# PSUM bank assignment and TensorE drain waits in the attention pipeline's tail of a fused attention and mixture-of-experts block

A Trainium2 kernel in raw Bass, reviewed for correctness before it was run.

## The reference

~~~python
import numpy as np
import jax
import jax.numpy as jnp
def _softmax(x, axis=-1):
    return jax.nn.softmax(x, axis=axis)
def _gelu(x):
    return jax.nn.gelu(x, approximate=True)
def _silu(x):
    return jax.nn.silu(x)
def _sigmoid(x):
    return jax.nn.sigmoid(x)
def _layernorm(x, axis=-1, eps=1e-05):
    m = jnp.mean(x, axis=axis, keepdims=True)
    v = jnp.var(x, axis=axis, keepdims=True)
    return (x - m) / jnp.sqrt(v + eps)
def _scatter_add(tgt, idx, src, axis=0):
    return tgt.at[idx].add(src)
def _segment_sum(src, seg, n):
    return jax.ops.segment_sum(src, seg, n)
kernel_name = 'mk_metaformer_d1_conv_nhwc256_r4_55d271'
def setup_inputs(seed: int=0):
    np.random.seed(seed)
    _w = jnp.asarray
    def _rec_inputs():
        import jax
        import jax.numpy as jnp
        _gk = jax.random.key(seed)
        x = 7.22e-05 + 1 * jax.random.normal(jax.random.fold_in(_gk, 1), (1, 16, 128, 64), jnp.float32)
        return x
    x = _rec_inputs()
    def _L0_conv_setup():
        import jax, jax.numpy as jnp
        import numpy as np
        N_DIMS = 64
        N_HEADS = 8
        DIM_HEAD = 16
        INNER = N_HEADS * DIM_HEAD
        EPS = 1e-05
        def _layernorm(x, g, b):
            mean = x.mean(-1, keepdims=True)
            var = ((x - mean) ** 2).mean(-1, keepdims=True)
            return g * (x - mean) / jnp.sqrt(var + EPS) + b
        key = jax.random.key(seed)
        ks = jax.random.split(key, 8)
        b, h, w, d = (1, 16, 128, N_DIMS)
        x = jax.random.normal(ks[0], (b, h, w, d), dtype=jnp.float32)
        s_in = 1.0 / np.sqrt(d)
        s_inner = 1.0 / np.sqrt(INNER)
        return {'x': x, 'ln_g': jnp.ones((d,), jnp.float32), 'ln_b': jnp.zeros((d,), jnp.float32), 'Wq': jax.random.normal(ks[1], (d, INNER), jnp.float32) * s_in, 'Wkv': jax.random.normal(ks[2], (d, 2 * INNER), jnp.float32) * s_in, 'Wg': jax.random.normal(ks[3], (d, INNER), jnp.float32) * 0.02, 'bg': jnp.ones((INNER,), jnp.float32), 'Wo': jax.random.normal(ks[4], (INNER, d), jnp.float32) * s_inner, 'bo': jnp.zeros((d,), jnp.float32)}
    _L0_conv_all = _L0_conv_setup()
    _L0_conv_in = {k: v for k, v in _L0_conv_all.items() if k in ('ln_g', 'ln_b', 'Wq', 'Wkv', 'Wg', 'bg', 'Wo', 'bo')}
    del _L0_conv_all
    def _L0_ffn_setup():
        import math
        import jax, jax.numpy as jnp
        import numpy as np
        CAPACITY_FACTOR = 1.25
        TOP_K = 2
        LN_EPS = 1e-05
        def _layer_norm(x, gamma, beta):
            mu = jnp.mean(x, axis=-1, keepdims=True)
            var = jnp.var(x, axis=-1, keepdims=True)
            return (x - mu) * jax.lax.rsqrt(var + LN_EPS) * gamma + beta
        key = jax.random.key(seed)
        ks = jax.random.split(key, 4)
        B, S, D, F, E = (8, 1024, 64, 128, 8)
        x = jax.random.normal(ks[0], (B, S, D), dtype=jnp.float32)
        Wr = jax.random.normal(ks[1], (D, E), dtype=jnp.float32) / np.sqrt(D)
        br = jnp.zeros((E,), jnp.float32)
        W1 = jax.random.normal(ks[2], (E, D, F), dtype=jnp.float32) / np.sqrt(D)
        b1 = jnp.zeros((E, F), jnp.float32)
        W2 = jax.random.normal(ks[3], (E, F, D), dtype=jnp.float32) / np.sqrt(F)
        b2 = jnp.zeros((E, D), jnp.float32)
        gamma = jnp.ones((D,), jnp.float32)
        beta = jnp.zeros((D,), jnp.float32)
        return {'x': x, 'Wr': Wr, 'br': br, 'W1': W1, 'b1': b1, 'W2': W2, 'b2': b2, 'gamma': gamma, 'beta': beta}
    _L0_ffn_all = _L0_ffn_setup()
    _L0_ffn_in = {k: v for k, v in _L0_ffn_all.items() if k in ('Wr', 'br', 'W1', 'b1', 'W2', 'b2', 'gamma', 'beta')}
    del _L0_ffn_all
    return {'x': x, 'L0_conv_ln_g': _L0_conv_in['ln_g'], 'L0_conv_ln_b': _L0_conv_in['ln_b'], 'L0_conv_Wq': _L0_conv_in['Wq'], 'L0_conv_Wkv': _L0_conv_in['Wkv'], 'L0_conv_Wg': _L0_conv_in['Wg'], 'L0_conv_bg': _L0_conv_in['bg'], 'L0_conv_Wo': _L0_conv_in['Wo'], 'L0_conv_bo': _L0_conv_in['bo'], 'L0_ffn_Wr': _L0_ffn_in['Wr'], 'L0_ffn_br': _L0_ffn_in['br'], 'L0_ffn_W1': _L0_ffn_in['W1'], 'L0_ffn_b1': _L0_ffn_in['b1'], 'L0_ffn_W2': _L0_ffn_in['W2'], 'L0_ffn_b2': _L0_ffn_in['b2'], 'L0_ffn_gamma': _L0_ffn_in['gamma'], 'L0_ffn_beta': _L0_ffn_in['beta']}
def reference(x, L0_conv_ln_g, L0_conv_ln_b, L0_conv_Wq, L0_conv_Wkv, L0_conv_Wg, L0_conv_bg, L0_conv_Wo, L0_conv_bo, L0_ffn_Wr, L0_ffn_br, L0_ffn_W1, L0_ffn_b1, L0_ffn_W2, L0_ffn_b2, L0_ffn_gamma, L0_ffn_beta):
    import jax
    import jax.numpy as jnp
    def _L0_conv_ref(x, ln_g, ln_b, Wq, Wkv, Wg, bg, Wo, bo):
        import jax, jax.numpy as jnp
        import numpy as np
        N_DIMS = 64
        N_HEADS = 8
        DIM_HEAD = 16
        INNER = N_HEADS * DIM_HEAD
        EPS = 1e-05
        def _layernorm(x, g, b):
            mean = x.mean(-1, keepdims=True)
            var = ((x - mean) ** 2).mean(-1, keepdims=True)
            return g * (x - mean) / jnp.sqrt(var + EPS) + b
        b, h, w, d = x.shape
        xn = _layernorm(x, ln_g, ln_b)
        xf = xn.reshape(b * h, w, d)
        q = xf @ Wq
        kv = xf @ Wkv
        k, v = (kv[..., :INNER], kv[..., INNER:])
        def split_heads(t):
            B, n, _ = t.shape
            return t.reshape(B, n, N_HEADS, DIM_HEAD).transpose(0, 2, 1, 3)
        q, k, v = map(split_heads, (q, k, v))
        q = q * DIM_HEAD ** (-0.5)
        dots = jnp.einsum('bhid,bhjd->bhij', q, k)
        dots = dots - jax.lax.stop_gradient(dots.max(axis=-1, keepdims=True))
        attn = jax.nn.softmax(dots, axis=-1)
        out = jnp.einsum('bhij,bhjd->bhid', attn, v)
        out = out.transpose(0, 2, 1, 3).reshape(b * h, w, INNER)
        gates = xf @ Wg + bg
        out = out * jax.nn.sigmoid(gates)
        out = out @ Wo + bo
        return out.reshape(b, h, w, d)
    def _L0_ffn_ref(x, Wr, br, W1, b1, W2, b2, gamma, beta):
        import math
        import jax, jax.numpy as jnp
        import numpy as np
        CAPACITY_FACTOR = 1.25
        TOP_K = 2
        LN_EPS = 1e-05
        def _layer_norm(x, gamma, beta):
            mu = jnp.mean(x, axis=-1, keepdims=True)
            var = jnp.var(x, axis=-1, keepdims=True)
            return (x - mu) * jax.lax.rsqrt(var + LN_EPS) * gamma + beta
        B, S, D = x.shape
        E = Wr.shape[1]
        N = B * S
        K = TOP_K
        logits = jnp.mean(x, axis=1) @ Wr + br
        routing_weights = jax.nn.softmax(logits, axis=-1)
        capacity = float(math.ceil(N * CAPACITY_FACTOR / E))
        expected_loads = routing_weights.sum(axis=0) * (N / B)
        scale = jnp.where(expected_loads > capacity, capacity / expected_loads, 1.0)
        routing_weights = jax.nn.softmax(routing_weights * scale, axis=-1)
        rw_tok = jnp.broadcast_to(routing_weights[:, None, :], (B, S, E)).reshape(N, E)
        top_w, top_i = jax.lax.top_k(rw_tok, K)
        top_w = jax.nn.softmax(top_w, axis=-1)
        xf = x.reshape(N, D)
        h = jax.nn.gelu(jnp.einsum('nd,edf->enf', xf, W1) + b1[:, None, :], approximate=False)
        y = jnp.einsum('enf,efd->end', h, W2) + b2[:, None, :]
        w_dense = jnp.zeros((N, E), x.dtype).at[jnp.arange(N)[:, None], top_i].add(top_w)
        out = jnp.einsum('ne,end->nd', w_dense, y).reshape(B, S, D)
        out = _layer_norm(out + x, gamma, beta)
        return out
    def _gn(v, G=32, eps=1e-05):
        B_, H_, W_, C_ = v.shape
        g = v.reshape(B_, H_, W_, G, C_ // G)
        m = jnp.mean(g, axis=(1, 2, 4), keepdims=True)
        s = jnp.var(g, axis=(1, 2, 4), keepdims=True)
        return ((g - m) / jnp.sqrt(s + eps)).reshape(v.shape)
    def _ln_c(v, eps=1e-06):
        m = jnp.mean(v, axis=-1, keepdims=True)
        s = jnp.var(v, axis=-1, keepdims=True)
        return (v - m) / jnp.sqrt(s + eps)
    def _ln_t(v, eps=1e-05):
        m = jnp.mean(v, axis=-1, keepdims=True)
        s = jnp.var(v, axis=-1, keepdims=True)
        return (v - m) / jnp.sqrt(s + eps)
    def _to_tokens(v):
        B_, H_, W_, C_ = v.shape
        return v.reshape(B_, H_ * W_, C_)
    def _from_tokens(t, like):
        return t.reshape(like.shape)
    x = x + _L0_conv_ref(_ln_c(x), L0_conv_ln_g, L0_conv_ln_b, L0_conv_Wq, L0_conv_Wkv, L0_conv_Wg, L0_conv_bg, L0_conv_Wo, L0_conv_bo)
    t = _to_tokens(x)
    t = t + _L0_ffn_ref(_ln_t(t), L0_ffn_Wr, L0_ffn_br, L0_ffn_W1, L0_ffn_b1, L0_ffn_W2, L0_ffn_b2, L0_ffn_gamma, L0_ffn_beta)
    x = _from_tokens(t, x)
    return x
_drawn_inputs = setup_inputs
def setup_inputs(seed=0):
    import zlib
    import numpy as np
    out = dict(_drawn_inputs(seed))
    spreads = {'L0_conv_ln_g': (1.0, 0.2),
     'L0_conv_ln_b': (0.0, 0.1),
     'L0_conv_bg': (1.0, 0.6),
     'L0_conv_bo': (0.0, 0.1),
     'L0_ffn_br': (0.0, 0.1),
     'L0_ffn_b1': (0.0, 0.394),
     'L0_ffn_b2': (0.0, 0.1),
     'L0_ffn_gamma': (1.0, 0.2),
     'L0_ffn_beta': (0.0, 0.1)}
    factors = {'L0_conv_Wg': 6.649, 'L0_ffn_Wr': 8.0}
    for name, (base, spread) in spreads.items():
        noise = np.random.default_rng([zlib.crc32(name.encode()), seed]).standard_normal(out[name].shape)
        drawn = base * np.exp(spread * noise) if base else spread * noise
        out[name] = jnp.asarray(drawn.astype(out[name].dtype))
    for name, factor in factors.items():
        out[name] = (out[name] * factor).astype(out[name].dtype)
    return out
~~~

## The kernel before

This version passed the check below.

Parts that the change does not touch are left out, as marked.

~~~python
from contextlib import ExitStack
import concourse.bass as bass
from concourse import mybir
F32 = mybir.dt.float32
F16 = mybir.dt.float16
U32 = mybir.dt.uint32
ALU = mybir.AluOpType
ACT = mybir.ActivationFunctionType
AX = mybir.AxisListType.X
ROWS, TOK, DIM = 16, 128, 64
HEADS, HD = 8, 16
INNER = HEADS * HD
EXPERTS, HID = 8, 128
TOKENS = ROWS * TOK
CHUNK = 4
CHUNKS = ROWS // CHUNK
EPS_OUTER, EPS_LN = 1e-6, 1e-5
CAPACITY = float(-(-TOKENS * 5 // (4 * EXPERTS)))
WSCALE = 64.0
SLOT, STACK = HD, 4 * HD
SHIFT = 3 * HD
QK = HEADS * STACK
STACKS = 2 * QK
VCOLS = 32
V_BUFS = 6
STEPS = ROWS + 9
S1_LATE, Q_LATE, U_LATE, GATED_LATE, OUT_LATE = 2, 3, 4, 5, 6
GROUPS = ((0, 2), (2, 4), (4, 8), (8, 12), (12, 16))
GROUP_LOAD = (0, 0, 1, 2, 2)
LOADS = ((0, 4), (4, 8), (8, 16))
CHUNK_LOAD = (0, 1, 2, 2)
MOMENTS_AT, CENTER_AT, SCALE_AT = (0, 0, 0, 1, 2), (0, 0, 0, 2, 3), (0, 0, 1, 3, 4)
SPLIT_AT, TRANSPOSE_AT = (0, 0, 2, 4, 6), (0, 1, 3, 5, 7)
V_BG, V_BO, V_GAMMA, V_BETA, V_ALL = 0, 128, 192, 256, 320
W_COLS = 4 * INNER
WARM_START, WARM_NORM, WARM_ROUTING = 4, 1, 5
def group_of(s):
    return next(g for g, (first, end) in enumerate(GROUPS) if first <= s < end)
def metaformer_kernel(nc, x, w, vectors, columns, w1, w2, b2, out):
    x_d = x.rearrange("p (s d) -> p s d", d=DIM)
    out_d = out.rearrange("p (s d) -> p s d", d=DIM)
    ctx = ExitStack()
    with ctx:
        def sb(name, shape, dt=F32):
            return ctx.enter_context(nc.sbuf_tensor(name, shape, dt))
        def sem(name):
            return ctx.enter_context(nc.semaphore(name))
        x_all = sb("x_all", [TOK, ROWS, DIM])
# ... lines 49 to 65 left out
        ident = sb("ident", [128, 128])
        ident16 = sb("ident16", [128, 128], F16)
        ones = sb("ones", [128, 128])
        table_warm = sb("table_warm", [TOK, 1])
        neg_half = sb("neg_half", [TOK, ROWS])
        w_hi = sb("w_hi", [2 * DIM, 4 * INNER], F16)
        w_lo = sb("w_lo", [2 * DIM, 4 * INNER], F16)
        stats = sb("stats", [TOK, ROWS, 6])
        stats2 = sb("stats2", [TOK, ROWS, 6])
# ... lines 75 to 77 left out
        x_bo = sb("x_bo", [TOK, ROWS, DIM])
        x_split = sb("x_split", [TOK, ROWS, 2, DIM], F16)
        x_t = sb("x_t", [2 * DIM, ROWS, TOK], F16)
        qkg = sb("qkg", [TOK, 4, 3 * INNER])
        stack = sb("stack", [TOK, 4, STACKS], F16)
        qk_t = sb("qk_t", [128, 4, 2, 4, TOK], F16)
        q2_t = sb("q2_t", [128, 2, 4, TOK], F16)
        v_aug = sb("v_aug", [TOK, V_BUFS, HEADS, VCOLS])
        gate = sb("gate", [TOK, 4, INNER])
# ... lines 87 to 96 left out
        tn = sb("tn", [TOK, ROWS, DIM])
        tn_split = sb("tn_split", [TOK, ROWS, 2, DIM], F16)
        tn_t = sb("tn_t", [2 * DIM, ROWS, TOK], F16)
        tc = sb("tc", [TOK, ROWS, DIM])
        t_beta = sb("t_beta", [TOK, ROWS, DIM])
# ... lines 102 to 114 left out
        b2_sel = sb("b2_sel", [TOK, DIM])
        w1_sel = sb("w1_sel", [2 * DIM, 2, 2, HID], F16)
        w2_sel = sb("w2_sel", [HID, 2, DIM])
        b1_sel = sb("b1_sel", [HID, 2])
        hid = sb("hid", [HID, 2, TOKENS])
        tn_b2 = sb("tn_b2", [TOK, ROWS, DIM])
        z = sb("z", [TOK, ROWS, DIM])
        stats3 = sb("stats3", [TOK, ROWS, 6])
        mv3 = sb("mv3", [TOK, ROWS, 2])
        rstd3 = sb("rstd3", [TOK, ROWS])
        zc = sb("zc", [TOK, ROWS, DIM])
        zn = sb("zn", [TOK, ROWS, DIM])
        zg = sb("zg", [TOK, ROWS, DIM])
        res = sb("res", [TOK, ROWS, DIM])
        B_PROJ, B_TURN, B_S1, B_S2, B_U, B_UT = 0, 1, 2, 4, 6, 7
        single = {b: ctx.enter_context(nc.psum_tensor(f"bank{b}", [128, 512], F32)) for b in (B_PROJ, B_TURN)}
        pairs = {b: ctx.enter_context(nc.psum_tensor(f"banks{b}", [128, 1024], F32)) for b in (B_S1, B_S2)}
        single.update({b: ctx.enter_context(nc.psum_tensor(f"bank{b}", [128, 512], F32)) for b in (B_U, B_UT)})
        bank = [single[i][:, :] if i in single else pairs[i // 2 * 2][:, i % 2 * 512:i % 2 * 512 + 512] for i in range(8)]
        proj_p = bank[B_PROJ][:, :]
        w_p = bank[B_S2][:, :]
        ogt_p = bank[B_TURN][:, 0:TOK]
        tq2_p = bank[B_UT][:, 256:512].bitcast(F16).rearrange("c (p t) -> c p t", p=4)
        s1_p = [bank[B_S1 + a][:, :].rearrange("q (p k) -> q p k", p=4) for a in range(2)]
        s2_p = [bank[B_S2 + a][:, :].rearrange("k (p q) -> k p q", p=4) for a in range(2)]
        s1_both_p = pairs[B_S1][:, :].rearrange("q (a p k) -> q a p k", a=2, p=4)
        s2_both_p = pairs[B_S2][:, :].rearrange("k (a p q) -> k a p q", a=2, p=4)
        u_p = bank[B_U][:, 0:2 * TOK].rearrange("c (a q) -> c a q", a=2)
        ut_p = bank[B_UT][:, 0:2 * TOK].rearrange("q (h c) -> q h c", h=HEADS)
        y_p = bank[B_U][:, 2 * TOK:2 * TOK + DIM]
        x_tp_p = bank[B_TURN][:, 128:384].bitcast(F16).rearrange("c (s t) -> c s t", s=CHUNK)
        tn_tp_p = [bank[B_S1 + c][:, 0:256].bitcast(F16).rearrange("c (s t) -> c s t", s=CHUNK)
                   for c in range(CHUNKS)]
        mean_p = bank[B_TURN][0:DIM, 0:1]
        logits_p = bank[B_PROJ][0:1, 0:EXPERTS]
        shares_p = bank[7][:, 0:2]
        z_p = [bank[c][:, 0:CHUNK * DIM].rearrange("t (s d) -> t s d", s=CHUNK) for c in range(CHUNKS)]
        ld = {n: sem(f"loaded_{n}") for n in ("x0", "x1", "x2", "w", "vectors", "columns", "w1", "w2", "b2")}
        pool_order = sem("pool_order")
        dve_order = sem("dve_order")
        consts = sem("consts")
        ident_ok = sem("ident_ok")
        buffers_ok = sem("buffers_ok")
        fold_ok, w_folded, w_hi_ok, w_lo_ok = sem("fold_ok"), sem("w_folded"), sem("w_hi_ok"), sem("w_lo_ok")
        w1_hi_ok, w1_lo_ok = sem("w1_hi_ok"), sem("w1_lo_ok")
        mv_ok, rstd_ok, centered_ok, xn_ok = sem("mv_ok"), sem("rstd_ok"), sem("centered_ok"), sem("xn_ok")
        x_hi_ok, x_split_ok, x_tp, x_t_ok = sem("x_hi_ok"), sem("x_split_ok"), sem("x_tp"), sem("x_t_ok")
        x_bo_ok = sem("x_bo_ok")
        stats2_ok, mv2_ok, rstd2_ok, tn_ok = sem("stats2_ok"), sem("mv2_ok"), sem("rstd2_ok"), sem("tn_ok")
        tc_ok = sem("tc_ok")
        tn_hi_ok, tn_split_ok, tn_tp, tn_t_ok = sem("tn_hi_ok"), sem("tn_split_ok"), sem("tn_tp"), sem("tn_t_ok")
        proj_done, qkg_ok, proj_copied = sem("proj_done"), sem("qkg_ok"), sem("proj_copied")
        split_ok, gate_ok, tanh_done = sem("split_ok"), sem("gate_ok"), sem("tanh_done")
        stack_turned = [sem("stack_turned_even"), sem("stack_turned_odd")]
        s1_done, max_done = sem("s1_done"), sem("max_done")
        tq2_done, tq2_copied = sem("tq2_done"), sem("tq2_copied")
        s2_done, exp_done = sem("s2_done"), sem("exp_done")
        pv_done, u_copied, ut_done, ut_read = sem("pv_done"), sem("u_copied"), sem("ut_done"), sem("ut_read")
        og_ok, ogt_done, ogt_copied = sem("og_ok"), sem("ogt_done"), sem("ogt_copied")
        wo_done, t_ok = sem("wo_done"), sem("t_ok")
        mean_done, mean_ok, logits_done = sem("mean_done"), sem("mean_ok"), sem("logits_done")
        r_max, r_exp, top_i_ok = sem("r_max"), sem("r_exp"), sem("top_i_ok")
# ... lines 177 to 186 left out
        WIDE = [TOK, CHUNK, DIM]
        def live(s):
            return 0 <= s < ROWS
        def stack_slots(b, q_slot, k_slot):
            return bass.AP(stack, b * STACKS + q_slot * SLOT,
                           [[4 * STACKS, TOK], [QK + (k_slot - q_slot) * SLOT, 2], [STACK, HEADS], [1, HD]])
        def stack_twice(b):
            return bass.AP(stack, b * STACKS, [[4 * STACKS, TOK], [QK + SLOT, 2], [STACK, HEADS], [SLOT, 2], [1, HD]])
        def pair(b, which, p):
            first = which * QK + 2 * STACK * p
            return stack[:, b, first:first + 2 * STACK]
        @block.sync
        def _(sp):
# ... lines 200 to 210 left out
            def turn_stacks(s):
# ... lines 212 to 216 left out
                sp.dma_start(qk_t[:, s % 4].rearrange("c a p t -> c (a p) t"), stack[:, s % 4, :],
                             transpose=True).then_inc(stack_turned[s % 2], 16)
            sp.wait_ge(buffers_ok, 1)
            for s in range(ROWS):
                turn_stacks(s)
# ... lines 222 to 227 left out
        def _(act):
# ... lines 229 to 232 left out
            def high_x(c):
                r = slice(*GROUPS[c])
                act.wait_ge(xn_ok, c + 1)
                nc.scalar.activation(x_split[:, r, 0, :], xn[:, r, :], ACT.Identity, bias=ones[:, 0:1]).then_inc(x_hi_ok, 1)
            def copy_x_t(c):
                act.wait_ge(x_tp, c + 1)
                first, end = GROUPS[c]
                nc.scalar.activation(x_t[:, first:end, :], x_tp_p[:, 0:end - first, :], ACT.Copy).then_inc(x_t_ok, 1)
            def projections(s):
                b = s % 4
# ... lines 243 to 254 left out
                nc.scalar.activation(v_aug[:, s % V_BUFS, :, 0:HD],
                                     proj_p[:, 3 * INNER:4 * INNER].rearrange("t (h c) -> t h c", h=HEADS),
                                     ACT.Copy, scale=1 / WSCALE).then_inc(proj_copied, 1)
            def gates(s):
                b = s % 4
                act.wait_ge(gate_ok, s + 2)
                if s >= 4:
                    act.wait_ge(ut_read, s - 2)
                nc.scalar.activation(th[:, b:b + 2, :], gate[:, b:b + 2, :], ACT.Tanh, scale=0.5).then_inc(tanh_done, 1)
            def probabilities(s):
# ... lines 265 to 268 left out
            def outputs(s):
                b = s % 2
                act.wait_ge(pv_done, s + 1)
                if s >= 2:
                    act.wait_ge(ut_done, s - 1)
                nc.scalar.activation(u_sb[:, b], u_p, ACT.Copy).then_inc(u_copied, 1)
            def gated(s):
                b = s % 2
                act.wait_ge(ogt_done, s + 1)
                if s >= 2:
                    act.wait_ge(wo_done, s - 1)
                nc.scalar.activation(og_t[:, b, :], ogt_p, ACT.Copy).then_inc(ogt_copied, 1)
            def high_t(c):
                r = slice(c * CHUNK, (c + 1) * CHUNK)
# ... lines 283 to 291 left out
            for t in range(STEPS):
# ... lines 293 to 295 left out
                for c in range(1, len(GROUPS)):
                    if t == TRANSPOSE_AT[c]:
                        copy_x_t(c)
                if t == 15:
                    high_t(0)
                if t == 19:
                    high_t(1)
                if live(t):
                    projections(t)
                if live(t - U_LATE):
                    outputs(t - U_LATE)
                if live(t - GATED_LATE):
                    gated(t - GATED_LATE)
                if live(t - 2) and t % 2 == 0:
                    gates(t - 2)
                if live(t - Q_LATE):
                    probabilities(t - Q_LATE)
            copy_tn_t(0)
# ... lines 314 to 327 left out
            for c in range(CHUNKS):
                for j in range(2):
                    n = 2 * c + j
                    act.wait_ge(fc1_done, n + 1)
                    nc.scalar.activation(hid[:, j, c * 512:(c + 1) * 512], bank[n][:, :], ACT.Gelu,
                                         bias=b1_sel[:, j:j + 1], scale=1 / WSCALE).then_inc(gelu_done, 1)
            for c in range(CHUNKS - 1):
                if c < 2:
                    act.wait_ge(zg_pool_ok, c + 1)
                else:
                    act.wait_ge(zg_ok, 1)
                act.wait_ge(rstd3_ok, c + 1)
# ... lines 340 to 346 left out
        def _(dve):
            order = [0]
            def then_next(instruction):
                order[0] += 1
                instruction.then_inc(dve_order, 1)
                dve.wait_ge(dve_order, order[0])
            nc.vector.memset(ones[:, :], 1.0).then_inc(consts, 1)
            nc.vector.memset(neg_half[:, :], -0.5).then_inc(consts, 1)
            def wide(c):
# ... lines 356 to 379 left out
                dve.wait_ge(xn_ok, c + 1)
                dve.wait_ge(x_hi_ok, c + 1)
                nc.vector.scalar_tensor_tensor(out=x_split[:, r, 1, :], in0=xn[:, r, :], scalar=1.0, in1=x_split[:, r, 0, :],
                                               op0=ALU.add, op1=ALU.subtract).then_inc(x_split_ok, 1)
            def fold_norm():
                dve.wait_ge(ld["w"], 16)
                then_next(nc.vector.tensor_scalar(gain[:, :], ln_b, ln_g, 1.0 / DIM, ALU.subtract, ALU.mult))
                dve.wait_ge(ident_ok, 1)
                nc.vector.tensor_scalar(fold[:, :, :], ident[0:DIM, 0:DIM].unsqueeze(1).broadcast_to([DIM, 2, DIM]),
                                        ln_g, gain[:, 0:1], ALU.mult, ALU.add).then_inc(fold_ok, 1)
            def maxima(s):
                b = s % 4
                dve.wait_ge(s1_done, s + 1)
                q = stack[:, b, 0:QK].rearrange("t (p a c) -> t a p c", p=4, a=2)
                nc.vector.tensor_reduce(q[:, :, :, SHIFT], s1_both_p, AX, ALU.max, negate=True).then_inc(max_done, 1)
            def copy_q(s):
                b = s % 2
                dve.wait_ge(tq2_done, s + 1)
                if s >= 2:
                    dve.wait_ge(s2_done, s - 1)
                nc.vector.tensor_copy(q2_t[:, b], tq2_p).then_inc(tq2_copied, 1)
            def gate_outputs(s):
                b = s % 4
                dve.wait_ge(ut_done, s + 1)
                dve.wait_ge(tanh_done, s // 2 + 1)
                if s >= 4:
                    dve.wait_ge(og_ok, s - 3)
                nc.vector.reciprocal(rden[:, b, :], ut_p[:, :, HD])
                nc.vector.scalar_tensor_tensor(out=og1[:, b, :].rearrange("t (h c) -> t h c", h=HEADS),
                                               in0=th[:, b, :].rearrange("t (h c) -> t h c", h=HEADS), scalar=1.0,
                                               in1=ut_p[:, :, 0:HD], op0=ALU.add, op1=ALU.mult).then_inc(ut_read, 1)
            def residual(s):
                dve.wait_ge(wo_done, s + 1)
                dve.wait_ge(x_bo_ok, s // CHUNK + 1)
                nc.vector.tensor_tensor(t_all[:, s, :], y_p, x_bo[:, s, :], ALU.add).then_inc(t_ok, 1)
            def row_stats(s):
                dve.wait_ge(t_ok, s + 1)
                nc.vector.bn_stats(stats2[:, s, :], t_all[:, s, :]).then_inc(stats2_ok, 1)
            def row_moments(s):
                dve.wait_ge(stats2_ok, s + 1)
                nc.vector.bn_aggr(mv2[:, s, :], stats2[:, s, :]).then_inc(mv2_ok, 1)
            def norm_t(c):
                r = slice(c * CHUNK, (c + 1) * CHUNK)
                dve.wait_ge(mv2_ok, (c + 1) * CHUNK)
                nc.vector.tensor_tensor(tc[:, r, :], t_all[:, r, :], mv2[:, r, 0:1].broadcast_to(WIDE),
                                        ALU.subtract).then_inc(tc_ok, 1)
                dve.wait_ge(tc_ok, c + 1)
                dve.wait_ge(rstd2_ok, c + 1)
                nc.vector.tensor_tensor(tn[:, r, :], tc[:, r, :], rstd2[:, r].unsqueeze(2).broadcast_to(WIDE),
                                        ALU.mult).then_inc(tn_ok, 1)
            moments(0)
            center_x(0)
            fold_norm()
            scale_x(0)
            moments(1)
            low_x(0)
            center_x(1)
            dve.wait_ge(w_hi_ok, 1)
            nc.vector.scalar_tensor_tensor(out=w_lo[:, :], in0=w_p, scalar=WSCALE, in1=w_hi[:, :],
                                           op0=ALU.mult, op1=ALU.subtract).then_inc(w_lo_ok, 1)
            scale_x(1)
            for t in range(STEPS):
                for c in range(1, len(GROUPS)):
                    if t == SPLIT_AT[c]:
                        low_x(c)
                for c in range(2, len(GROUPS)):
                    if t == SCALE_AT[c]:
                        scale_x(c)
                for c in range(2, len(GROUPS)):
                    if t == MOMENTS_AT[c]:
                        moments(c)
                for c in range(2, len(GROUPS)):
                    if t == CENTER_AT[c]:
                        center_x(c)
                if t == 1:
                    dve.wait_ge(buffers_ok, 1)
                if live(t - S1_LATE):
                    maxima(t - S1_LATE)
                if live(t - U_LATE):
                    gate_outputs(t - U_LATE)
                if live(t - OUT_LATE):
                    residual(t - OUT_LATE)
                if live(t - S1_LATE):
                    copy_q(t - S1_LATE)
                if live(t - OUT_LATE - 1):
                    row_stats(t - OUT_LATE - 1)
                if live(t - OUT_LATE - 2):
                    row_moments(t - OUT_LATE - 2)
            norm_t(2)
            norm_t(3)
            dve.wait_ge(mean_done, 1)
            nc.vector.tensor_scalar(mean_col[:, :], mean_p, 1.0 / TOKENS, None, ALU.mult).then_inc(mean_ok, 1)
            dve.wait_ge(logits_done, 1)
            nc.vector.tensor_reduce(soft_max[0:1, 0:1], logits_p, AX, ALU.max, negate=True).then_inc(r_max, 1)
            dve.wait_ge(r_exp, 1)
            then_next(nc.vector.reciprocal(soft_inv[0:1, 0:1], soft_sum[0:1, 0:1]))
            then_next(nc.vector.tensor_scalar(capped[0:1, :], soft[0:1, 0, :], soft_inv[0:1, 0:1], CAPACITY / TOKENS,
                                              ALU.mult, ALU.min))
            nc.vector.tensor_reduce(soft_max[0:1, 1:2], capped[0:1, :], AX, ALU.max, negate=True).then_inc(r_max, 1)
            dve.wait_ge(r_exp, 2)
# ... lines 480 to 549 left out
        def _(pool):
# ... lines 551 to 587 left out
            def add_beta(c):
                r = slice(c * CHUNK, (c + 1) * CHUNK)
                pool.wait_ge(ld["vectors"], 16)
                pool.wait_ge(t_ok, (c + 1) * CHUNK)
                nc.gpsimd.tensor_tensor(t_beta[:, r, :], t_all[:, r, :], beta_b.unsqueeze(1).broadcast_to(WIDE),
                                        ALU.add).then_inc(t_beta_ok, 1)
# ... lines 594 to 599 left out
            def low(s):
                b = s % 4
                pool.wait_ge(qkg_ok, s + 1)
                nc.gpsimd.tensor_tensor(stack_slots(b, 2, 0),
                                        qkg[:, b, 0:2 * INNER].rearrange("t (a h c) -> t a h c", a=2, h=HEADS),
                                        stack_slots(b, 0, 1), ALU.subtract).then_inc(split_ok, 1)
            def divide(s):
                b = s % 4
                pool.wait_ge(ut_read, s + 1)
                if s >= 4:
                    pool.wait_ge(ogt_done, s - 3)
# ... lines 611 to 614 left out
            pool.wait_ge(consts, 2)
            nc.gpsimd.affine_select(out=ident[:, :], in_=ones[:, :], compare_op=ALU.is_equal, fill=0.0, base=0,
                                    pattern=[[-1, 128]], channel_multiplier=1).then_inc(ident_ok, 1)
            pool.wait_ge(ident_ok, 1)
            nc.gpsimd.tensor_copy(ident16[:, :], ident[:, :]).then_inc(ident_ok, 1)
            for first in (0, QK):
                v = stack[:, :, first:first + QK].rearrange("t b (h c) -> t b h c", c=STACK)
# ... lines 622 to 625 left out
            then_next(nc.gpsimd.memset(v_aug[:, :, :, HD], 2.0))
            pool.sem_inc(buffers_ok, 1)
            power_x(0)
            power_x(1)
            for t in range(STEPS):
                if t in (3, 6, 8, 10):
                    add_bo((3, 6, 8, 10).index(t))
                for c in range(2):
                    if t == 12 + 4 * c:
                        center_t(c)
                    if t == 13 + 4 * c:
                        power_t(c)
                    if t == 14 + 4 * c:
                        scale_t(c)
                    if t == 15 + 4 * c:
                        low_t(c)
                if live(t):
                    low(t)
                    if t == 0:
                        pool.wait_ge(ld["vectors"], 16)
                    gate_input(t)
                for c in range(2, len(GROUPS)):
                    if t == MOMENTS_AT[c]:
                        power_x(c)
                if live(t - U_LATE):
                    divide(t - U_LATE)
            power_t(2)
            power_t(3)
            low_t(2)
            low_t(3)
            for c in range(CHUNKS):
                add_beta(c)
            pool.wait_ge(top_i_ok, 1)
            expert = [pool.value_load(top_i[0:1, j:j + 1], min_val=0, max_val=EXPERTS - 1) for j in range(2)]
            pool.wait_ge(ld["columns"], 16)
            for j in range(2):
                nc.gpsimd.tensor_copy(b1_sel[:, j:j + 1], b1_t[:, bass.ds(expert[j], 1)]).then_inc(b1_sel_ok, 1)
            pool.wait_ge(ld["b2"], 16)
            for j in range(2):
                last = nc.gpsimd.tensor_copy(b2_pick[:, j, :], b2_b[:, bass.ds(expert[j], 1), :].rearrange("t e d -> t (e d)"))
            then_next(last)
            pool.wait_ge(shares_b_ok, 1)
            for j in range(2):
                last = nc.gpsimd.tensor_scalar(b2_part[:, j, :], b2_pick[:, j, :], shares_b[:, j:j + 1], None, ALU.mult)
            then_next(last)
            then_next(nc.gpsimd.tensor_tensor(b2_sel[:, :], b2_part[:, 0, :], b2_part[:, 1, :], ALU.add))
            for c in range(CHUNKS):
                r = slice(c * CHUNK, (c + 1) * CHUNK)
                nc.gpsimd.tensor_tensor(tn_b2[:, r, :], tn[:, r, :], b2_sel[:, :].unsqueeze(1).broadcast_to(WIDE),
                                        ALU.add).then_inc(tn_b2_ok, 1)
            for c in range(CHUNKS):
                pool.wait_ge(mv3_ok, c + 1)
                power((c * CHUNK, (c + 1) * CHUNK), mv3, rstd3, 1.0, EPS_LN, rstd3_ok)
                if c < 2:
                    r = slice(c * CHUNK, (c + 1) * CHUNK)
                    pool.wait_ge(zc_ok, c + 1)
                    pool.wait_ge(ld["vectors"], 16)
                    nc.gpsimd.tensor_tensor(zg[:, r, :], zc[:, r, :], gamma_b.unsqueeze(1).broadcast_to(WIDE),
                                            ALU.mult).then_inc(zg_pool_ok, 1)
                if 0 < c < CHUNKS - 1:
                    r = slice((c - 1) * CHUNK, c * CHUNK)
                    pool.wait_ge(zn_ok, c)
                    nc.gpsimd.tensor_tensor(res[:, r, :], zn[:, r, :], t_beta[:, r, :], ALU.add).then_inc(res_ok[c - 1], 1)
        @block.tensor
        def _(pe):
            def transpose_x(c):
                pe.wait_ge(x_split_ok, c + 1)
                if c > 0:
                    pe.wait_ge(x_t_ok, c)
                if TRANSPOSE_AT[c] > GATED_LATE:
                    pe.wait_ge(ogt_copied, TRANSPOSE_AT[c] - GATED_LATE)
                first, end = GROUPS[c]
                for i in range(end - first):
                    last = nc.tensor.transpose(x_tp_p[:, i, :], x_split[:, first + i].rearrange("t l d -> t (l d)"),
                                               ident16[:, :])
                last.then_inc(x_tp, 1)
            def project(s):
                pe.wait_ge(x_t_ok, group_of(s) + 1)
                if s > 0:
                    pe.wait_ge(proj_copied, s)
                if s == 0:
                    pe.wait_ge(w_hi_ok, 1)
                nc.tensor.matmul(proj_p, x_t[:, s, :], w_hi[:, :], start=True, stop=False)
                if s == 0:
                    pe.wait_ge(w_lo_ok, 1)
                nc.tensor.matmul(proj_p, x_t[:, s, :], w_lo[:, :], start=False, stop=True).then_inc(proj_done, 1)
            def scores(s):
                b = s % 4
                pe.wait_ge(stack_turned[s % 2], 16 * (s // 2 + 1))
                if s > 0:
                    pe.wait_ge(max_done, s)
                for p in range(4):
                    for a in range(2):
                        r = slice(64 * a, 64 * a + SHIFT)
                        last = nc.tensor.matmul(s1_p[a][:, p, :], qk_t[r, b, 0, p, :], qk_t[r, b, 1, p, :],
                                                start=True, stop=True)
                last.then_inc(s1_done, 1)
            def transpose_q(s):
                b = s % 4
                pe.wait_ge(max_done, s + 1)
                if s > 0:
                    pe.wait_ge(tq2_copied, s)
                if s > 1:
                    pe.wait_ge(ut_read, s - 1)
                for p in range(4):
                    last = nc.tensor.transpose(tq2_p[:, p, :], pair(b, 0, p), ident16[:, :])
                last.then_inc(tq2_done, 1)
            def shifted_scores(s):
                b = s % 2
                pe.wait_ge(tq2_copied, s + 1)
                if s > 0:
                    pe.wait_ge(exp_done, s)
                for p in range(4):
                    for a in range(2):
                        r = slice(64 * a, 64 * a + STACK)
                        last = nc.tensor.matmul(s2_p[a][:, p, :], qk_t[r, s % 4, 1, p, :], q2_t[r, b, p, :],
                                                start=True, stop=True)
                last.then_inc(s2_done, 1)
            def values(s):
                b = s % V_BUFS
                pe.wait_ge(exp_done, s + 1)
                pe.wait_ge(proj_copied, s + 1)
                if s > 0:
                    pe.wait_ge(u_copied, s)
                if s > 2:
                    pe.wait_ge(t_ok, s - 2)
                for a in range(2):
                    for p in range(4):
                        last = nc.tensor.matmul(u_p[32 * p:32 * p + 32, a, :], v_aug[:, b, 2 * p + a, :],
                                                prob[:, s % 2, a, p, :], start=True, stop=True)
                last.then_inc(pv_done, 1)
            def transpose_outputs(s):
                pe.wait_ge(u_copied, s + 1)
                pe.wait_ge(tq2_copied, min(s + 2, ROWS))
                if s == ROWS - 1:
                    pe.wait_ge(ut_read, s)
                for a in range(2):
                    last = nc.tensor.transpose(ut_p.rearrange("q (p a) c -> q p a c", a=2)[:, :, a, :],
                                               u_sb[:, s % 2, a, :], ident[:, :])
                last.then_inc(ut_done, 1)
            def transpose_gated(s):
                pe.wait_ge(og_ok, s + 1)
                pe.wait_ge(x_t_ok, sum(at <= s + GATED_LATE for at in TRANSPOSE_AT))
                if s > 0:
                    pe.wait_ge(ogt_copied, s)
                nc.tensor.transpose(ogt_p, og[:, s % 4, :], ident[:, :]).then_inc(ogt_done, 1)
            def project_out(s):
                if s == 0:
                    pe.wait_ge(ld["columns"], 16)
                pe.wait_ge(ogt_copied, s + 1)
                pe.wait_ge(u_copied, min(s + 3, ROWS))
                if s > 0:
                    pe.wait_ge(t_ok, s)
                nc.tensor.matmul(y_p, og_t[:, s % 2, :], wo, start=True, stop=True).then_inc(wo_done, 1)
            def sum_tokens(c):
                pe.wait_ge(tc_ok, c + 1)
                pe.wait_ge(rstd2_ok, c + 1)
                for s in range(c * CHUNK, (c + 1) * CHUNK):
                    last = nc.tensor.matmul(mean_p, tc[:, s, :], rstd2[:, s:s + 1], start=s == 0, stop=s == ROWS - 1)
                if c == CHUNKS - 1:
                    last.then_inc(mean_done, 1)
            def transpose_tn(c):
                pe.wait_ge(tn_split_ok, c + 1)
                if c < 2:
                    pe.wait_ge(max_done, ROWS)
                else:
                    pe.wait_ge(exp_done, ROWS)
                for i in range(CHUNK):
                    last = nc.tensor.transpose(tn_tp_p[c][:, i, :],
                                               tn_split[:, c * CHUNK + i].rearrange("t l d -> t (l d)"), ident16[:, :])
                last.then_inc(tn_tp, 1)
            def stay_warm(target, columns, count):
                with pe.Fori(0, count):
                    for _ in range(4):
                        nc.tensor.matmul(target, ident16[:, :], columns, start=True, stop=True)
            def filler(count):
                for _ in range(count):
                    nc.tensor.matmul(bank[B_S2 + 1][:, 0:256], ident16[:, :], ones[:, :].bitcast(F16), start=True, stop=True)
            pe.wait_ge(ident_ok, 2)
            stay_warm(bank[B_S1][:, 0:256], ones[:, :].bitcast(F16), WARM_START)
            pe.wait_ge(fold_ok, 1)
            nc.tensor.matmul(w_p, fold[:, :, :].rearrange("d a c -> d (a c)"), w_in[:, 0:W_COLS], start=True,
                             stop=True).then_inc(w_folded, 1)
            transpose_x(0)
            def between_last_rows():
                pe.wait_ge(proj_copied, ROWS)
                stay_warm(bank[B_PROJ][:, 0:256], ones[:, :].bitcast(F16), 1)
            for t in range(STEPS):
                if t == 1:
                    pe.wait_ge(buffers_ok, 1)
                for c in range(1, len(GROUPS)):
                    if t == TRANSPOSE_AT[c]:
                        transpose_x(c)
                for _ in range({19: 1, 20: 2, 21: 1}.get(t, 0)):
                    between_last_rows()
                if t == 20:
                    transpose_tn(0)
                    transpose_tn(1)
                if t == 1:
                    filler(8)
                if live(t):
                    project(t)
                if t <= 2:
                    filler(6)
                if live(t - Q_LATE):
                    transpose_q(t - Q_LATE)
                if live(t - S1_LATE):
                    scores(t - S1_LATE)
                if live(t - U_LATE):
                    values(t - U_LATE)
                if live(t - GATED_LATE):
                    transpose_gated(t - GATED_LATE)
                if live(t - Q_LATE):
                    shifted_scores(t - Q_LATE)
                if live(t - U_LATE):
                    transpose_outputs(t - U_LATE)
                if live(t - OUT_LATE):
                    project_out(t - OUT_LATE)
            pe.wait_ge(ld["columns"], 16)
            nc.tensor.matmul(logits_p, ones[0:1, 0:1], br_row, start=True, stop=False)
            for c in range(CHUNKS):
                sum_tokens(c)
                if c == CHUNKS - 2:
                    pe.wait_ge(t_ok, ROWS)
                    stay_warm(bank[B_U][:, 0:256], ones[:, :].bitcast(F16), WARM_NORM)
            pe.wait_ge(mean_ok, 1)
            nc.tensor.matmul(logits_p, mean_col[:, :], wr, start=False, stop=True).then_inc(logits_done, 1)
            transpose_tn(2)
            transpose_tn(3)
            stay_warm(bank[B_U][:, 0:256], ones[:, :].bitcast(F16), WARM_ROUTING)
            def fc1(c):
                pe.wait_ge(tn_t_ok, c + 1)
                for j in range(2):
                    n = 2 * c + j
                    if n in (2, 4):
                        pe.wait_ge(tn_t_ok, n // 2 + 2)
                    if n == 7:
                        pe.wait_ge(shares_b_ok, 1)
                    for part in range(2):
                        if c == 0:
                            pe.wait_ge(w1_lo_ok if part else w1_hi_ok, j + 1)
                        last = nc.tensor.matmul(bank[n][:, :], w1_sel[:, j, part, :],
                                                tn_t[:, c * CHUNK:(c + 1) * CHUNK, :].rearrange("c s t -> c (s t)"),
                                                start=part == 0, stop=part == 1)
                    last.then_inc(fc1_done, 1)
            def fc2(c):
                pe.wait_ge(gelu_done, 2 * c + 2)
                pe.wait_ge(w2_sel_ok, 2)
                for i in range(CHUNK):
                    s = c * CHUNK + i
                    for j in range(2):
                        last = nc.tensor.matmul(z_p[c][:, i, :], hid[:, j, s * TOK:(s + 1) * TOK], w2_sel[:, j, :],
                                                start=j == 0, stop=j == 1)
                last.then_inc(fc2_done, 1)
            fc1(0)
            pe.wait_ge(shares_ok, 1)
            nc.tensor.matmul(shares_p, ones[0:1, :], shares[0:1, :], start=True, stop=True).then_inc(shares_done, 1)
            fc1(1)
            for c in range(CHUNKS):
# ... lines 885 to 887 left out
def kernel(**inputs):
# ... lines 889 to 899 left out
    laid_out = {
# ... lines 901 to 906 left out
        "w1": _np.tile(a["L0_ffn_W1"].transpose(1, 0, 2).reshape(DIM, EXPERTS * HID), (2, 1)),
# ... lines 908 to 912 left out
    for name, value in laid_out.items():
        value = _np.ascontiguousarray(value)
        arrays[f"in_{name}"] = value
        args.append(nc.dram_tensor(f"in_{name}", value.shape, _mybir.dt.from_np(value.dtype), kind="ExternalInput").ap())
    args.append(nc.dram_tensor("out_0", (TOK, ROWS * DIM), _mybir.dt.float32, kind="ExternalOutput").ap())
# ... lines 918 to 921 left out
~~~

## The change

The change moves the last rows' query transposes (from row `Q_FREE` on) out of the bank shared with the output transposes and into the projection bank, which is idle once all sixteen projections are copied. The warm-keeping matmuls that used the projection bank move to the first score bank, which is idle once the last row maxima are taken. Hand-computed wait counts on TensorE are replaced by `issued` counters and a `drained` helper, so each wait follows the issue order by itself. A separate `UT_LATE` constant lets the lateness of the output transposes be set on its own.

~~~diff
--- before.py
+++ after.py
@@ -23,9 +23,11 @@
 STACKS = 2 * QK
 VCOLS = 32
 V_BUFS = 6
 STEPS = ROWS + 9
+Q_FREE = 13
 S1_LATE, Q_LATE, U_LATE, GATED_LATE, OUT_LATE = 2, 3, 4, 5, 6
+UT_LATE = 4
 GROUPS = ((0, 2), (2, 4), (4, 8), (8, 12), (12, 16))
 GROUP_LOAD = (0, 0, 1, 2, 2)
 LOADS = ((0, 4), (4, 8), (8, 16))
 CHUNK_LOAD = (0, 1, 2, 2)
@@ -134,8 +136,9 @@
         proj_p = bank[B_PROJ][:, :]
         w_p = bank[B_S2][:, :]
         ogt_p = bank[B_TURN][:, 0:TOK]
         tq2_p = bank[B_UT][:, 256:512].bitcast(F16).rearrange("c (p t) -> c p t", p=4)
+        tq2_free_p = bank[B_PROJ][:, 0:256].bitcast(F16).rearrange("c (p t) -> c p t", p=4)
         s1_p = [bank[B_S1 + a][:, :].rearrange("q (p k) -> q p k", p=4) for a in range(2)]
         s2_p = [bank[B_S2 + a][:, :].rearrange("k (p q) -> k p q", p=4) for a in range(2)]
         s1_both_p = pairs[B_S1][:, :].rearrange("q (a p k) -> q a p k", a=2, p=4)
         s2_both_p = pairs[B_S2][:, :].rearrange("k (a p q) -> k a p q", a=2, p=4)
@@ -396,9 +399,9 @@
                 b = s % 2
                 dve.wait_ge(tq2_done, s + 1)
                 if s >= 2:
                     dve.wait_ge(s2_done, s - 1)
-                nc.vector.tensor_copy(q2_t[:, b], tq2_p).then_inc(tq2_copied, 1)
+                nc.vector.tensor_copy(q2_t[:, b], tq2_free_p if s >= Q_FREE else tq2_p).then_inc(tq2_copied, 1)
             def gate_outputs(s):
                 b = s % 4
                 dve.wait_ge(ut_done, s + 1)
                 dve.wait_ge(tanh_done, s // 2 + 1)
@@ -438,8 +441,10 @@
             nc.vector.scalar_tensor_tensor(out=w_lo[:, :], in0=w_p, scalar=WSCALE, in1=w_hi[:, :],
                                            op0=ALU.mult, op1=ALU.subtract).then_inc(w_lo_ok, 1)
             scale_x(1)
             for t in range(STEPS):
+                if t == 1:
+                    dve.wait_ge(buffers_ok, 1)
                 for c in range(1, len(GROUPS)):
                     if t == SPLIT_AT[c]:
                         low_x(c)
                 for c in range(2, len(GROUPS)):
@@ -450,14 +455,12 @@
                         moments(c)
                 for c in range(2, len(GROUPS)):
                     if t == CENTER_AT[c]:
                         center_x(c)
-                if t == 1:
-                    dve.wait_ge(buffers_ok, 1)
                 if live(t - S1_LATE):
                     maxima(t - S1_LATE)
-                if live(t - U_LATE):
-                    gate_outputs(t - U_LATE)
+                if live(t - UT_LATE):
+                    gate_outputs(t - UT_LATE)
                 if live(t - OUT_LATE):
                     residual(t - OUT_LATE)
                 if live(t - S1_LATE):
                     copy_q(t - S1_LATE)
@@ -646,10 +649,10 @@
                     gate_input(t)
                 for c in range(2, len(GROUPS)):
                     if t == MOMENTS_AT[c]:
                         power_x(c)
-                if live(t - U_LATE):
-                    divide(t - U_LATE)
+                if live(t - UT_LATE):
+                    divide(t - UT_LATE)
             power_t(2)
             power_t(3)
             low_t(2)
             low_t(3)
@@ -687,14 +690,17 @@
                     pool.wait_ge(zn_ok, c)
                     nc.gpsimd.tensor_tensor(res[:, r, :], zn[:, r, :], t_beta[:, r, :], ALU.add).then_inc(res_ok[c - 1], 1)
         @block.tensor
         def _(pe):
+            issued = {"x": 0, "u": 0, "y": 0, "turned": 0, "gated": 0, "q": 0}
+            def drained(name, signal):
+                if issued[name] > 0:
+                    pe.wait_ge(signal, issued[name])
             def transpose_x(c):
                 pe.wait_ge(x_split_ok, c + 1)
-                if c > 0:
-                    pe.wait_ge(x_t_ok, c)
-                if TRANSPOSE_AT[c] > GATED_LATE:
-                    pe.wait_ge(ogt_copied, TRANSPOSE_AT[c] - GATED_LATE)
+                drained("x", x_t_ok)
+                drained("gated", ogt_copied)
+                issued["x"] += 1
                 first, end = GROUPS[c]
                 for i in range(end - first):
                     last = nc.tensor.transpose(x_tp_p[:, i, :], x_split[:, first + i].rearrange("t l d -> t (l d)"),
                                                ident16[:, :])
@@ -722,14 +728,16 @@
                 last.then_inc(s1_done, 1)
             def transpose_q(s):
                 b = s % 4
                 pe.wait_ge(max_done, s + 1)
-                if s > 0:
-                    pe.wait_ge(tq2_copied, s)
-                if s > 1:
-                    pe.wait_ge(ut_read, s - 1)
+                drained("q", tq2_copied)
+                if s < Q_FREE:
+                    drained("turned", ut_read)
+                elif s == Q_FREE:
+                    pe.wait_ge(proj_copied, ROWS)
+                issued["q"] += 1
                 for p in range(4):
-                    last = nc.tensor.transpose(tq2_p[:, p, :], pair(b, 0, p), ident16[:, :])
+                    last = nc.tensor.transpose((tq2_free_p if s >= Q_FREE else tq2_p)[:, p, :], pair(b, 0, p), ident16[:, :])
                 last.then_inc(tq2_done, 1)
             def shifted_scores(s):
                 b = s % 2
                 pe.wait_ge(tq2_copied, s + 1)
@@ -744,39 +752,38 @@
             def values(s):
                 b = s % V_BUFS
                 pe.wait_ge(exp_done, s + 1)
                 pe.wait_ge(proj_copied, s + 1)
-                if s > 0:
-                    pe.wait_ge(u_copied, s)
-                if s > 2:
-                    pe.wait_ge(t_ok, s - 2)
+                drained("u", u_copied)
+                drained("y", t_ok)
+                issued["u"] += 1
                 for a in range(2):
                     for p in range(4):
                         last = nc.tensor.matmul(u_p[32 * p:32 * p + 32, a, :], v_aug[:, b, 2 * p + a, :],
                                                 prob[:, s % 2, a, p, :], start=True, stop=True)
                 last.then_inc(pv_done, 1)
             def transpose_outputs(s):
                 pe.wait_ge(u_copied, s + 1)
-                pe.wait_ge(tq2_copied, min(s + 2, ROWS))
-                if s == ROWS - 1:
-                    pe.wait_ge(ut_read, s)
+                drained("turned", ut_read)
+                drained("q", tq2_copied)
+                issued["turned"] += 1
                 for a in range(2):
                     last = nc.tensor.transpose(ut_p.rearrange("q (p a) c -> q p a c", a=2)[:, :, a, :],
                                                u_sb[:, s % 2, a, :], ident[:, :])
                 last.then_inc(ut_done, 1)
             def transpose_gated(s):
                 pe.wait_ge(og_ok, s + 1)
-                pe.wait_ge(x_t_ok, sum(at <= s + GATED_LATE for at in TRANSPOSE_AT))
-                if s > 0:
-                    pe.wait_ge(ogt_copied, s)
+                drained("gated", ogt_copied)
+                drained("x", x_t_ok)
+                issued["gated"] += 1
                 nc.tensor.transpose(ogt_p, og[:, s % 4, :], ident[:, :]).then_inc(ogt_done, 1)
             def project_out(s):
                 if s == 0:
                     pe.wait_ge(ld["columns"], 16)
                 pe.wait_ge(ogt_copied, s + 1)
-                pe.wait_ge(u_copied, min(s + 3, ROWS))
-                if s > 0:
-                    pe.wait_ge(t_ok, s)
+                drained("u", u_copied)
+                drained("y", t_ok)
+                issued["y"] += 1
                 nc.tensor.matmul(y_p, og_t[:, s % 2, :], wo, start=True, stop=True).then_inc(wo_done, 1)
             def sum_tokens(c):
                 pe.wait_ge(tc_ok, c + 1)
                 pe.wait_ge(rstd2_ok, c + 1)
@@ -807,10 +814,10 @@
             nc.tensor.matmul(w_p, fold[:, :, :].rearrange("d a c -> d (a c)"), w_in[:, 0:W_COLS], start=True,
                              stop=True).then_inc(w_folded, 1)
             transpose_x(0)
             def between_last_rows():
-                pe.wait_ge(proj_copied, ROWS)
-                stay_warm(bank[B_PROJ][:, 0:256], ones[:, :].bitcast(F16), 1)
+                pe.wait_ge(max_done, ROWS)
+                stay_warm(bank[B_S1][:, 0:256], ones[:, :].bitcast(F16), 1)
             for t in range(STEPS):
                 if t == 1:
                     pe.wait_ge(buffers_ok, 1)
                 for c in range(1, len(GROUPS)):
@@ -819,8 +826,9 @@
                 for _ in range({19: 1, 20: 2, 21: 1}.get(t, 0)):
                     between_last_rows()
                 if t == 20:
                     transpose_tn(0)
+                if t == 20:
                     transpose_tn(1)
                 if t == 1:
                     filler(8)
                 if live(t):
@@ -836,10 +844,10 @@
                 if live(t - GATED_LATE):
                     transpose_gated(t - GATED_LATE)
                 if live(t - Q_LATE):
                     shifted_scores(t - Q_LATE)
-                if live(t - U_LATE):
-                    transpose_outputs(t - U_LATE)
+                if live(t - UT_LATE):
+                    transpose_outputs(t - UT_LATE)
                 if live(t - OUT_LATE):
                     project_out(t - OUT_LATE)
             pe.wait_ge(ld["columns"], 16)
             nc.tensor.matmul(logits_p, ones[0:1, 0:1], br_row, start=True, stop=False)
~~~

## The check

The check is the build for the chip, then a run in the instruction-level simulator with its race detector on. The run must end, and the outputs must be finite and agree with the reference within bounds. The ways it can end:

A. it passes
B. a data race: two accesses to the same memory (SBUF, PSUM or DRAM) that nothing orders, a PSUM bank conflict among them
C. a semaphore race: a wait that different increments can meet, or an increment or clear that is not ordered with a wait and can change what the wait sees
D. deadlock or hang: instructions wait on each other for ever, whether the build finds the cycle, the simulator stops, or the run times out
E. NaN or inf turns up in an output or on the way
F. wrong values: finite, but they differ from the reference by more than the check allows
G. a read of memory that was never written or still holds another tile's data, or an access out of bounds
H. the build refuses the kernel: no space, an operand or instruction that the hardware rules do not allow, or a check of the builder such as low-precision accumulation
I. the chip stops the program with an error

## The review, before the run

**Drain counters.** Each `drained` count was compared with the old expression at the step where the function is called.
- `values(s)` at step s+4 sees `u` = s and `y` = s-2, as before.
- `project_out(s)` at step s+6 sees `u` = min(s+3, 16) and `y` = s, as before.
- `transpose_gated(s)` sees `gated` = s and the same count of x groups as the old `sum(...)`.
- `transpose_x(4)` at step 7 sees `gated` = 2, which equals 7 - `GATED_LATE`.
- `transpose_q(s)` sees `q` = s and `turned` = s-1.
- `transpose_outputs(s)` sees `q` = min(s+2, 16). Its `turned` = s is the value that `transpose_q(s+1)` used to wait for one call earlier.

These counts are safe.

**Bank 0 as `tq2_free_p`.** Row 13 is transposed at step 16 after `pe.wait_ge(proj_copied, ROWS)`, and the last `project` was issued at step 15.
- `project_out(9)` at step 15 already needs `u_copied` at 12. ScalarE produces that after `projections(15)`, so the new wait closes no cycle.
- Rows 14 and 15 wait for `tq2_copied`, and `copy_q` picks the same view by the same test.
- `shifted_scores(15)` waits for `tq2_copied` at 16, so the later `logits_p` write to bank 0 is ordered too.
- The view has the same shape and dtype as `tq2_p`.

**Bank 7.** `ut_p` and the early `tq2_p` keep their waits. Rows from 13 on only relax the query side.

**DVE's `buffers_ok` wait.** It moves to the top of step 1. GpSimd increments it before `power_x(0)`, with nothing pending on DVE after `consts`. This cannot deadlock.

**`UT_LATE`.** It is 4, equal to `U_LATE`, so the schedule is unchanged.

**Warm matmuls in bank 2.** This place deserves the least trust. `between_last_rows` now does `pe.wait_ge(max_done, ROWS)` and then `stay_warm(bank[B_S1][:, 0:256], ...)`. It is called by `{19: 1, 20: 2, 21: 1}`.
- At step 19, and at step 20 before the transposes, the bank is free. `scores(15)` ran at step 17 and `max_done` = 16 covers its reader.
- At step 20 `transpose_tn(0)` then writes `tn_tp_p[0]`, which is `bank[B_S1 + 0][:, 0:256]`. These are the same 256 columns of bank 2.
- At step 21 the fourth call writes those columns again. Its only wait, `max_done` at 16, was met long before.

The reader of `tn_tp_p[0]` is `copy_tn_t(0)` on ScalarE, called after ScalarE's whole step loop. That loop's last work is `gated(15)`, which needs `ogt_done` = 16 from `transpose_gated(15)` at PE step 20. The copy therefore cannot start before that point.

After it, PE issues only `project_out(14)` and then goes straight to the step-21 warm matmuls. `project_out(14)` waits for `ogt_copied` 15, `u_copied` 16 and `t_ok` 14. None of these counts says that the copy has finished.

The body of `copy_tn_t` is not shown. Its natural wait is `tn_tp` ≥ 1, posted at step 20, which does not cover a PE write at step 21. The PE write and the ScalarE read of bank 2 are then unordered. The Trainium skill's PSUM page says that two engines on one bank and quadrant need a semaphore between them, and that the hardware does not arbitrate.

If the warm matmul lands first, the copy reads fp32 results of 0 and 1.875 viewed as fp16. Those are finite, so chunk 0 of `tn_t` would be wrong with no NaN. A later wait inside the copy would turn the race into wrong values without repairing the data.

The old code was safe because the warm target was bank 0, which holds no transposed tokens.

**Other possibilities.** No new semaphore is shared between producers. Shapes and operand rules match forms already in use.

Chances: A 4%, B 85%, C 1%, D 3%, E 1%, F 4%, G 1%, H 1%, I 0%.

Forecast: B

## The result

The version failed with a data race.

~~~text
PsumBankConflict: PSUM bank conflict (core 0): Activation READ(banks2) and the earlier PE WRITE(banks2) both use PSUM bank 2, partitions 0-31, and nothing orders them: the earlier instruction is PE instruction #626 and engine Activation is only synchronized with PE instructions through #621. Two engines may not access one 2048-byte PSUM bank within the same 32-partition quadrant at the same time, reads included and whether or not their bytes overlap (here partitions 0-127 on PE and 0-127 on Activation): the bank is one single-ported RAM per partition and the hardware does not arbitrate. On trn2 the NEFF runs to completion and NRT reports TRAINIUM_NC_ERROR_TYPE_PSUM_COLLISION (NRT_EXEC_COMPLETED_WITH_ERR, code 1004), a colliding read can return corrupted data and a colliding Activation or DVE write is mostly dropped; measured for every pairing of a PE write, an Activation read or write and a DVE read or write in one block, clean across quadrants and across banks. Order the two with a semaphore wait, or put them on different banks. (neuron-cc's scheduler fences such pairs, in a pass concourse does not run; Tile serializes the accesses to each PSUM bank.)
Prior Instruction I-2318 :  PE Matmult out=[dt.float32@banks2_set:[[1024, 128], [1, 256]]] in=[dt.float16@ones_set:[[256, 128], [1, 256]], dt.float16@ident16_set:[[128, 128], [1, 128]]] start_tensor_calc=True stop_tensor_calc=True tile_size=(128, 128) tile_position=(0, 0) 
Current Instruction I-429 : ACT Activation wait:S[tn_tp]>=1 out=[dt.float16@tn_t_set:[[2048, 128], [1, 512]]] in=[dt.float16@banks2_set:[[2048, 128], [1, 512]], 0, 1, 0] func=ActivationFunctionType.Copy  update:S[tn_t_ok]++1
~~~

## The repair

A later version passed the same check. Against the failing version:

~~~diff
--- before.py
+++ after.py
@@ -799,48 +799,51 @@
                     pe.wait_ge(exp_done, ROWS)
                 for i in range(CHUNK):
                     last = nc.tensor.transpose(tn_tp_p[c][:, i, :],
                                                tn_split[:, c * CHUNK + i].rearrange("t l d -> t (l d)"), ident16[:, :])
                 last.then_inc(tn_tp, 1)
             def stay_warm(target, columns, count):
                 with pe.Fori(0, count):
                     for _ in range(4):
                         nc.tensor.matmul(target, ident16[:, :], columns, start=True, stop=True)
-            def filler(count):
+            def filler(count, target=B_S2):
                 for _ in range(count):
-                    nc.tensor.matmul(bank[B_S2 + 1][:, 0:256], ident16[:, :], ones[:, :].bitcast(F16), start=True, stop=True)
+                    nc.tensor.matmul(bank[target][:, 0:256], ident16[:, :], ones[:, :].bitcast(F16), start=True, stop=True)
             pe.wait_ge(ident_ok, 2)
             stay_warm(bank[B_S1][:, 0:256], ones[:, :].bitcast(F16), WARM_START)
             pe.wait_ge(fold_ok, 1)
             nc.tensor.matmul(w_p, fold[:, :, :].rearrange("d a c -> d (a c)"), w_in[:, 0:W_COLS], start=True,
                              stop=True).then_inc(w_folded, 1)
             transpose_x(0)
             def between_last_rows():
-                pe.wait_ge(max_done, ROWS)
-                stay_warm(bank[B_S1][:, 0:256], ones[:, :].bitcast(F16), 1)
+                pe.wait_ge(tq2_copied, ROWS)
+                stay_warm(bank[B_PROJ][:, 0:256], ones[:, :].bitcast(F16), 1)
             for t in range(STEPS):
                 if t == 1:
                     pe.wait_ge(buffers_ok, 1)
                 for c in range(1, len(GROUPS)):
                     if t == TRANSPOSE_AT[c]:
                         transpose_x(c)
                 for _ in range({19: 1, 20: 2, 21: 1}.get(t, 0)):
                     between_last_rows()
                 if t == 20:
                     transpose_tn(0)
                 if t == 20:
                     transpose_tn(1)
                 if t == 1:
                     filler(8)
                 if live(t):
                     project(t)
                 if t <= 2:
                     filler(6)
+                elif t <= 6:
+                    pe.wait_ge(max_done, t - S1_LATE)
+                    filler(4, B_S1)
                 if live(t - Q_LATE):
                     transpose_q(t - Q_LATE)
                 if live(t - S1_LATE):
                     scores(t - S1_LATE)
                 if live(t - U_LATE):
                     values(t - U_LATE)
                 if live(t - GATED_LATE):
                     transpose_gated(t - GATED_LATE)
                 if live(t - Q_LATE):
~~~

## Which parts matter

Each of these was run through the same check:

- only the part of the repair at lines 808 to 810 (from `def filler(count):`) of the failing version: failed with a data race, as before
- only the part of the repair at lines 818 to 819 (from `pe.wait_ge(max_done, ROWS)`) of the failing version: passed the check

## Why

**The fault.** The change moved the warm-keeping matmuls of `between_last_rows` from bank 0 to bank 2:

`pe.wait_ge(max_done, ROWS)`
`stay_warm(bank[B_S1][:, 0:256], ones[:, :].bitcast(F16), 1)`

`B_S1` is 2. `tn_tp_p` is built from `bank[B_S1 + c][:, 0:256]`, so `tn_tp_p[0]` is exactly the same 256 columns. The wait on `max_done` covers only the old user of bank 2, the score maxima. It says nothing about the transposed tokens that arrive there later.

**Order of events.** `between_last_rows` is called by `{19: 1, 20: 2, 21: 1}`.

1. On PE, the calls at steps 19 and 20 come before `transpose_tn(0)`, which is issued at step 20 and increments `tn_tp`.
2. Still in step 20, PE issues `transpose_tn(1)`, `transpose_gated(15)` and `project_out(14)`.
3. At step 21, PE writes bank 2 again. `max_done` has long been 16, so that wait does not hold PE back.
4. ScalarE runs `copy_tn_t(0)` after its step loop. The tool prints its wait as `wait:S[tn_tp]>=1`, which is met at step 20.

**Which call the tool names.** The earlier PE instruction has `ones_set` and `ident16_set` as inputs and 256 columns of `banks2_set` as output, so it is a `stay_warm` matmul. The `WARM_START` matmuls and the calls at steps 19 and 20 precede the `tn_tp` increment in PE order, so the copy is ordered after them. Only the call at step 21 remains. Nothing orders it with the copy in either direction: the copy does not wait for it, and it does not wait for `tn_t_ok`.

**The repair.** Lines 818 to 819 alone pass the check, so they are the cure. They send the warm matmuls back to `bank[B_PROJ]`, which holds no transposed tokens at these steps.

They also replace the wait by `pe.wait_ge(tq2_copied, ROWS)`. Bank 0 now holds `tq2_free_p` for rows 13 to 15, and its reader is `copy_q`. A count of 16 says that the last of those copies is done. `transpose_q(13)` already waited for `proj_copied` at 16, so the projection readers are covered too. `shifted_scores(15)` at step 18 already makes PE wait for the same count, before the first warm call, so the wait closes no cycle.

This removes the shared bank and orders the new one by its last reader. It does not merely silence the checker.

**Unrelated lines.** The `filler` part at lines 808 to 810, run alone, fails with a data race as before. The extra `filler(4, B_S1)` calls at steps 3 to 6 are not needed to pass, since lines 818 to 819 passed without them. They put more warm work at the start of the pipeline.

Within the original change, the `drained` counters, `UT_LATE`, the moved `buffers_ok` wait and the `tq2_free_p` view also stand unaltered in the passing run.

**Not settled.** The message does not say which of the four matmuls of the step-21 call is #626, or which PE instruction is #621. Whether the old wait, `proj_copied`, would have been enough in bank 0 was not run. By the code it does not name the reader of `tq2_free_p`, but `shifted_scores(15)` at step 18 already makes PE wait for `tq2_copied` at 16, so the order should hold with either wait. Dropping the step-21 call while staying in bank 2 should also remove this conflict (not run).

## On a chip

Yes, whenever the step-21 matmuls and the copy overlap in time. The Trainium skill's PSUM page states that a TensorE write and a ScalarE read on one bank and quadrant raise a collision error, that the run still completes with status 1004, and that the read mostly returns wrong data. By the code, a warm matmul that finishes before the copy starts would do harm without a collision, because it overwrites the transposed tokens of chunk 0.

## The review in hindsight

The forecast was right, and the review named the place, the call and the reader. The deciding step was to list every user of bank 2's first 256 columns in PE order and then ask about the call after the transposes: "At step 21 the fourth call writes those columns again. Its only wait, `max_done` at 16, was met long before."

It then closed the two escapes. The waits of `project_out(14)` were counted as `ogt_copied` 15, `u_copied` 16 and `t_ok` 14, and none of them depends on the copy. The wait inside `copy_tn_t` was inferred as `tn_tp` ≥ 1, and the tool's line for the Activation instruction confirms it.

The review also cleared bank 0 as the new home of rows 13 to 15. The run with only lines 818 to 819 agrees, since the relocated transposes remain in it.

No real flaw stands out.

## What to carry to other kernels

When filler or warm-keeping matmuls move to another PSUM bank, treat them as real writes and list every later tenant of that bank, not only the one that has just finished. A wait on the previous reader covers only the filler calls issued before the bank's next tenant; each repeated call must be checked against what was put in the bank between the calls. When a bank receives a new tenant, check that every later write to it is ordered after that tenant's last reader, as the wait for `tq2_copied` at 16 states in the repair.
